# A change to a kernel

A Trainium2 kernel in raw Bass. Each change is traced through the code before it is run; then its result is given, and at the end why.

## The inputs

From the reference program:

~~~python
kernel_name = 'mk_gps_d1_gnn_r8_19b7ab'
~~~

The reference program's inputs, by name, type and shape:

~~~text
x: float32 [2500, 256]
src: int32 [42500]
dst: int32 [42500]
edge_attr_18: float32 [42500, 18]
edge_attr_256: float32 [42500, 256]
edge_attr_54: float32 [42500, 54]
L0_gnn_w_f1a: float32 [54, 64]
L0_gnn_w_f1b: float32 [64, 256]
L0_gnn_w_f2a: float32 [18, 64]
L0_gnn_w_f2b: float32 [64, 256]
L0_gnn_c1_wl: float32 [256, 256]
L0_gnn_c1_bl: float32 [256]
L0_gnn_c1_wr: float32 [256, 256]
L0_gnn_c2_wl: float32 [256, 256]
L0_gnn_c2_bl: float32 [256]
L0_gnn_c2_wr: float32 [256, 256]
L0_gnn_lin1_w: float32 [256, 256]
L0_gnn_lin1_b: float32 [256]
L0_gnn_lin2_w: float32 [256, 256]
L0_gnn_lin2_b: float32 [256]
L0_gnn_cat_w: float32 [512, 256]
L0_gnn_cat_b: float32 [256]
L0_gnn_gn_w: float32 [256]
L0_gnn_gn_b: float32 [256]
L0_gnn_gn_ms: float32 [256]
L0_mix_wq: float32 [256, 256]
L0_mix_bq: float32 [256]
L0_mix_wk: float32 [256, 256]
L0_mix_bk: float32 [256]
L0_mix_wv: float32 [256, 256]
L0_mix_bv: float32 [256]
L0_mix_wo: float32 [256, 256]
L0_mix_bo: float32 [256]
L0_ffn_W_gat: float32 [256, 16]
L0_ffn_att_src: float32 [4, 4]
L0_ffn_att_dst: float32 [4, 4]
L0_ffn_b_gat: float32 [16]
L0_ffn_ln_gamma: float32 [16]
L0_ffn_ln_beta: float32 [16]
L0_ffn_W1: float32 [4, 256, 512]
L0_ffn_b1: float32 [4, 512]
L0_ffn_W2: float32 [4, 512, 256]
L0_ffn_b2: float32 [4, 256]
L0_ffn_edge_index: int32 [2, 131072]
~~~

## The kernel

This version passes the check below. Parts that the changes do not touch are left out, as marked.

~~~python
from contextlib import ExitStack
import numpy as np
import concourse.bass as bass
from concourse import mybir
ALU = mybir.AluOpType
ACT = mybir.ActivationFunctionType
F32 = mybir.dt.float32
BF16 = mybir.dt.bfloat16
I32 = mybir.dt.int32
AX = mybir.AxisListType.X
RMAX = bass.bass_isa.ReduceOp.max
P = 128
N = 2500
C = 256
NB = 125
T = N // NB
NW = 500
NC = N // NW
BW = NW // NB
E1 = 42500
CT = 7
CH = P * CT
NCH = 48
# ... lines 24 to 29 stand in the diff
HEADS, NEXP = 4, 4
HE = HEADS * NEXP
TS = HE + HEADS
TD = 2 * HEADS
# ... lines 34 to 39 stand in the diff
CNT = 52
CCOLS = CNT * ROUNDS
# ... lines 42 to 46 left out
class Steps:
    def __init__(self, eng, sem):
        self.eng, self.sem, self.base, self.k = eng, sem, 0, 0
    def did(self, ins):
        ins.then_inc(self.sem, 1)
        self.k += 1
    def settle(self):
        self.eng.wait_ge(self.sem, self.base + self.k)
    def then(self, ins):
        self.did(ins)
        self.settle()
    def restart(self, base):
        self.base, self.k = base, 0
def build(nc, x, src, dst, ea54, ea256, edges, wf1aT, wf1b, wlrT, lin, catw, vecs,
          wkv, bkv, wq, wo, wgat, atts, attd, bgat, lng, lnb,
          w1, b1, w2, b2, out):
    with ExitStack() as ctx:
        def sb(name, shape, dt=F32):
            return ctx.enter_context(nc.sbuf_tensor(name, shape, dt))
        def sem(name):
            return ctx.enter_context(nc.semaphore(name))
        psum = ctx.enter_context(nc.psum_tensor("psum", [P, 8, 512], F32))
        bank = [psum[:, i, :] for i in range(8)]
        xn_d = nc.dram_tensor("xn_rows", [N, C], F32).ap()
# ... lines 71 to 76 stand in the diff
        ones = sb("ones", [P, P])
        iota = sb("iota", [P, P])
        hmask = sb("hmask", [P, P])
        stats = sb("stats", [P, T, 6])
        mv = sb("mv", [P, T, 2])
# ... lines 82 to 87 stand in the diff
        fbias = sb("fbias", [P, 4])
        srt = sb("srt", [P, 8])
        small = sb("small", [P, 2 * NWIN])
        ared = sb("ared", [P, 2 * NWIN])
        cellf = sb("cellf", [P, 8])
        celli = sb("celli", [P, 8], I32)
# ... lines 94 to 105 left out
        LOW = 20856
        low = sb("low", [P, LOW])
        HIGH = 15400
        high = sb("high", [P, HIGH])
        def cut(buf, off, *shape, dt=None):
            n = int(np.prod(shape))
            v = buf[:, off:off + n]
            if dt is not None:
                v = v.bitcast(dt)
                if dt == BF16:
                    shape = shape[:-1] + (shape[-1] * 2,)
            if len(shape) == 1:
                return v
            names = "abcd"[:len(shape)]
            return v.rearrange(f"p ({' '.join(names)}) -> p {' '.join(names)}",
                               **{c: s for c, s in zip(names[1:], shape[1:])})
# ... lines 122 to 124 left out
        mixT = cut(low, o, 2, N); o += 2 * N
# ... lines 126 to 129 left out
        wf = cut(low, o, C); o += C
        assert o <= LOW
        rows_n = cut(low, 0, T, C)
# ... lines 133 to 150 stand in the diff
        gate = [m[:, :, C:2 * C] for m in msgs]
# ... lines 152 to 159 left out
        HT = cut(high, o, 2, N)
        rows2 = cut(high, o, T, C); o += T * C
# ... lines 162 to 168 left out
        tab = cut(high, o, T, 24); o += T * 24
        td = cut(high, o, T, TD); o += T * TD
# ... lines 171 to 181 left out
        V = cut(high, o, G, TS); o += G * TS
# ... lines 183 to 185 left out
        wg = cut(high, o, 2, 24); o += 48
        attb = cut(high, o, 2 * HE); o += 2 * HE
        mx = cut(high, o, 16); o += 16
# ... lines 189 to 194 stand in the diff
        o = GATS
# ... lines 196 to 213 left out
        assert o <= 4096
# ... lines 215 to 221 stand in the diff
        s_vec = sem("vector_steps")
        s_vec2 = sem("vector_steps_second_half")
        s_mark = sem("waits_passed")
        s_act = sem("scalar_steps")
        s_fold = sem("folds_multiplied")
        s_foldc = sem("folds_copied")
        s_st = sem("stats_ready")
        s_sd = sem("deviation_ready")
        s_xn = sem("rows_normalised")
        s_xnd = sem("rows_stored")
        s_tp = sem("rows_transposed")
# ... lines 233 to 249 stand in the diff
        s_dl = sem("destinations_loaded")
        s_dm = sem("windows_measured")
        s_ar = sem("reduced_over_partitions")
# ... lines 253 to 272 left out
        s_ct = sem("cat_taken")
# ... lines 274 to 279 stand in the diff
        s_w1 = [sem(f"expert_weights_loaded{i}") for i in range(2)]
        s_gl = sem("gat_vectors_loaded")
        s_wg = sem("gat_weights_ready")
        s_tt = sem("tables_multiplied")
# ... lines 284 to 289 stand in the diff
        s_z = sem("logits_ready")
# ... lines 291 to 307 left out
        x_v = x.rearrange("(t p) c -> p t c", p=NB)
# ... lines 309 to 311 left out
        def over(v, *shape):
            return v.unsqueeze(len(shape) - 1).broadcast_to(shape)
# ... lines 314 to 320 stand in the diff
            sp.dma_start(high[0:64, 0:54], wf1aT).then_inc(s_w[0], 16)
            sp.dma_start(high[0:64, 64:64 + C], wf1b).then_inc(s_w[0], 16)
            sp.dma_start(cols[:, 0:2 * CMU], vecs).then_inc(s_w[0], 16)
            sp.dma_start(b1c[:, :], b1).then_inc(s_w[0], 16)
            sp.dma_start(wkv_s, wkv.rearrange("(k p) n -> p k n", p=P)).then_inc(s_w[1], 16)
            sp.dma_start(bkv_s, bkv.partition_broadcast(P)).then_inc(s_w[1], 16)
# ... lines 327 to 350 left out
            sp.dma_start(esrc, edges[0].rearrange("(p c) -> p c", p=P)).then_inc(s_el, 16)
            sp.dma_start(edst, edges[1].rearrange("(p c) -> p c", p=P)).then_inc(s_el, 16)
# ... lines 353 to 359 stand in the diff
            for i, v in enumerate((bgat, lng, lnb)):
                sp.dma_start(bgb[:, HE * i:HE * i + HE], v.partition_broadcast(P)).then_inc(s_gl, 16)
# ... lines 362 to 367 stand in the diff
            sp.dma_start(last[:, 0:TS], tsrc_d[N - 1, :].partition_broadcast(P)).then_inc(s_last, 16)
# ... lines 369 to 382 left out
        def _(pool):
# ... lines 384 to 394 left out
            with pool.Fori(0, npass) as p:
                with pool.Fori(0, NCH // DEPTH) as i:
                    for j in range(DEPTH):
                        pool.wait_ge(s_idx[j], (p * (NCH // DEPTH) + i) * 16 + 16)
                        pool.sem_inc(s_mark, 1)
                        for t in range(CT):
                            pool.indirect_dma_start(
                                gath[j][:, t, :], None, xn_d,
                                bass.IndirectOffsetOnAxis(ap=srci[:, j, t:t + 1], axis=0)).then_inc(s_gath[j], 16)
# ... lines 404 to 410 stand in the diff
                pool.wait_ge(s_ki, r + 1)
                pool.sem_inc(s_mark, 1)
                for t in range(G):
                    pool.indirect_dma_start(GA[:, t, :], None, tsrc_d,
                                            bass.IndirectOffsetOnAxis(ap=sI[:, t:t + 1], axis=0)).then_inc(s_gg, 16)
                    pool.indirect_dma_start(GB[:, t, :], None, tdst_d,
                                            bass.IndirectOffsetOnAxis(ap=dG[:, t:t + 1], axis=0)).then_inc(s_gg, 16)
# ... lines 418 to 422 left out
        def _(pe):
# ... lines 424 to 432 left out
            for b in range(2):
                for mm in range(2):
                    for k in range(2):
                        ins = pe.matmul(bank[5][:, 2 * b + mm:2 * b + mm + 1], linw[:, b, k, P * mm:P * mm + P],
# ... lines 437 to 495 stand in the diff
                pe.wait_ge(s_feat[j % 2], use * 16)
# ... lines 497 to 538 left out
            with pe.Fori(0, NC) as n:
# ... lines 540 to 551 left out
                for mm in range(2):
                    pe.wait_ge(s_ct, n * 2 + (mm + 1))
                    for k in range(4):
# ... lines 555 to 576 stand in the diff
            pe.matmul(bank[7][0:RB, 0:RB], zeros[:, 0:RB], zeros[:, 0:RB], start=True, stop=True,
# ... lines 578 to 618 left out
        def _(act):
# ... lines 620 to 622 left out
            act.sem_inc(s_wcp, 2)
            act.sem_inc(s_acc, 2)
            act.sem_inc(s_wt, 2)
            act.sem_inc(s_sc, 2)
            act.sem_inc(s_cs, 1)
            act.sem_inc(s_yt, 2)
            act.sem_inc(s_y, 2)
            act.sem_inc(s_h2, 4)
# ... lines 631 to 640 stand in the diff
            act.wait_ge(s_fold, 3)
# ... lines 642 to 671 stand in the diff
                with act.Fori(0, NWIN // 2) as i:
                    for w in range(2):
# ... lines 674 to 676 left out
                        act.copy(wsum[w], bank[w]).then_inc(s_wcp, 1)
            act.wait_ge(s_scat, npass * NCH + DEPTH)
            with act.Fori(0, NC) as n:
                act.wait_ge(s_cp, n * 2 + 2)
                for u in range(4):
                    act.wait_ge(s_de, n * 4 + (u + 1))
                    act.activation(L[:, u, :], bank[u][:, 0:NW], ACT.Identity,
                                   bias=fbias[:, u:u + 1]).then_inc(s_da, 1)
# ... lines 685 to 691 stand in the diff
                               accum_out=col(CVAR, mm)).then_inc(s_gs, 1)
# ... lines 693 to 700 stand in the diff
            for e in range(NEXP):
                with act.Fori(0, NC) as n:
                    r = n + e * NC
                    for h in range(2):
                        act.wait_ge(s_y, r * 2 + (h + 1))
                        for mm in range(HM):
                            act.wait_ge(s_h1, r * 8 + (h * 4 + mm + 1))
# ... lines 708 to 716 left out
            act.activation(es[0:NB], es[0:NB], ACT.Exp).then_inc(s_ez, 1)
            act.activation(el[0:NB], el[0:NB], ACT.Exp).then_inc(s_ez, 1)
            act.wait_ge(s_a1, 2)
            act.activation(sd[0:NB, :], sc[0:NB, :, 0], ACT.Sqrt, bias=epsc[0:NB, :]).then_inc(s_ez, 1)
            act.wait_ge(s_a1, 3)
            act.activation(gg[0:NB], gg[0:NB], ACT.Exp).then_inc(s_ez, 1)
        @block.vector
        def _(dve):
# ... lines 725 to 730 stand in the diff
            for g in range(4):
# ... lines 732 to 736 left out
            st.then(dve.tensor_copy(drel[:, :, :], drel[:, :, :].bitcast(I32)))
            st.did(dve.tensor_reduce(small[:, 0:NWIN], drel_w, AX, ALU.min))
# ... lines 739 to 760 stand in the diff
            st.did(TT(drel_w, drel_w, over(ared[:, 0:NWIN], P, NWIN, 2 * CT), ALU.add))
            st.then(TT(small[:, 0:NWIN], ared[:, NWIN:2 * NWIN], ared[:, 0:NWIN], ALU.add))
            st.then(dve.tensor_reduce(cellf[:, 0:1], small[:, 0:NWIN], AX, ALU.max))
# ... lines 764 to 766 left out
            st.did(TS1(basef[:, :], ared[0:1, 0:NWIN], -1.0, None, ALU.mult))
            st.settle()
            dve.tensor_copy(basei[:, :], basef[:, :]).then_inc(s_base, 1)
# ... lines 770 to 786 stand in the diff
            dve.wait_ge(s_kvs, T)
            st.settle()
            for c in range(2):
                st.did(TT(kvbd[:, c, 0, :], bank[6 + c][:, 0:P], hmask[:, :], ALU.mult))
                ins = TS1(kvbd[:, c, 1, :], hmask[:, :], bank[6 + c][:, P:P + 1], None, ALU.mult)
# ... lines 792 to 813 stand in the diff
            halves = (slice(0, 4), slice(4, CT))
            banks = (psum[:, 2:4, :].rearrange("p b (t c) -> p (b t) c", c=C),
                     psum[:, 4:6, :].rearrange("p b (t c) -> p (b t) c", c=C)[:, 0:CT - 4, :])
# ... lines 817 to 857 left out
            v0 = npass * 2 + v0
# ... lines 859 to 874 left out
            dve.wait_ge(s_ar, 2)
# ... lines 876 to 879 left out
            st.then(TS1(cellf[:, 1:3], cellf[:, 1:3], -MAGIC, 1.0, ALU.add, ALU.max))
            st.then(dve.tensor_copy(celli[:, 1:3], cellf[:, 1:3]))
# ... lines 882 to 888 stand in the diff
                st.did(dve.match_replace(ekey, srt[:, :], ekey, 0.0))
                st.then(dve.tensor_copy(kbuf[:, bass.ds(s * 8, 8)], srt[:, :]))
                dve.sem_inc(s_mark, 1)
            with dve.Fori(0, NC) as n:
                st.restart(n * (3 * SORTS) + v0)
                for u in range(4):
# ... lines 895 to 911 stand in the diff
            dve.wait_ge(s_gq, 1)
# ... lines 913 to 951 stand in the diff
            def indices(r):
                st.then(TS1(kI, kbuf[:, bass.ds(r * G, G)], -1.0, None, ALU.add))
# ... lines 954 to 958 left out
                dve.sem_inc(s_ki, 1) if False else None
# ... lines 960 to 991 left out
            v0 = st.k
# ... lines 993 to 1007 left out
            v0 = v0 + ROUNDS * per
# ... lines 1009 to 1013 left out
            v0 = rem * per + v0
# ... lines 1015 to 1116 left out
    out = nc.dram_tensor("out_rows", (N, C), F32, kind="ExternalOutput").ap()
# ... lines 1118 to 1120 left out
~~~

## The check

Each version is built for the chip and then run in the instruction-level simulator with its race detector on. The run must end, and the outputs must be finite and agree with the reference within bounds. A version can fail by a data race, a semaphore race, a deadlock, NaN or inf, wrong values, a read of memory that it has not written, or a refusal by the build. The simulator fills memory that was never written with NaN and refuses most reads of bytes that still belong to an earlier tile.

## Change 1, to the kernel above

~~~diff
--- before.py
+++ after.py
@@ -24,6 +24,7 @@
 WIN = 128
 NWIN = NCH // 2
 DEPTH = 3
+KV = 4
 BODY = 12
 E2 = 131072
 EC = E2 // P
@@ -34,6 +35,7 @@
 G = 6
 HG = 3
 ROUNDS = NC * NEXP
+SAFE = 16.0
 SORTS = 4
 KCAP = EC + 8
 RB = 50
@@ -71,6 +73,7 @@
         tsrc_d = nc.dram_tensor("source_rows", [N, TS], F32).ap()
         tdst_d = nc.dram_tensor("dest_rows", [N, TD], F32).ap()
         agg_d = nc.dram_tensor("counts", [RB, RB], F32).ap()
+        smax_d = nc.dram_tensor("segment_maxima", [N, HEADS], F32).ap()
         x_rows = sb("x_rows", [P, T, C])
         xT = sb("xT", [P, 2, N])
         ident = sb("ident", [P, P])
@@ -82,6 +85,8 @@
         sd = sb("sd", [P, T])
         rs = sb("rs", [P, T])
         epsc = sb("epsc", [P, 1])
+        tinyc = sb("tinyc", [P, 1])
+        gsum = sb("gsum", [P, 2, NC])
         NCOL = 14
         cols = sb("cols", [P, 2 * NCOL])
         b1c = sb("b1c", [P, NEXP * HM])
@@ -133,18 +138,24 @@
         m = T * C
         wkv_s = cut(low, m, 2, 512); m += 1024
         bkv_s = cut(low, m, 512); m += 512
-        kraw = cut(low, m, 2, C); m += 512
-        kexp = cut(low, m, 2, C); m += 512
-        vrow = cut(low, m, 2, 2, P + 1); m += 4 * (P + 1)
+        kraw = cut(low, m, KV, C); m += KV * C
+        kexp = cut(low, m, KV, C); m += KV * C
+        vrow = cut(low, m, KV, 2, P + 1); m += KV * 2 * (P + 1)
         kvbd = cut(low, m, 2, 2, P); m += 512
         assert m <= 4 * HTW
         m = 0
         qraw = cut(low, m, 2, NW); m += 2 * NW
+        qrel = cut(low, m, 2, NW); m += 2 * NW
         qexp = cut(low, m, 2, NW); m += 2 * NW
         nrm = cut(low, m, 2, NW); m += 2 * NW
         att = cut(low, m, 2, NW); m += 2 * NW
         assert m <= T * C
         Y = cut(low, 0, T, NEXP, C)
+        smt = cut(low, 0, N, HEADS)
+        smf = cut(low, 0, N * HEADS)
+        smr = cut(low, N * HEADS, N * HEADS)
+        smo = cut(low, N * HEADS, N)
+        niota = cut(low, N * HEADS + N, N)
         o = 0
         msgs = [cut(high, o + i * CT * 2 * C, CT, 2 * C) for i in range(DEPTH)]; o += DEPTH * CT * 2 * C
         gath = [m[:, :, 0:C] for m in msgs]
@@ -189,6 +200,14 @@
         mall = cut(high, o, 16); o += 16
         GATS = o
         o = 4096
+        ssrc = cut(high, o, EC, dt=I32); o += EC
+        sdst = cut(high, o, EC, dt=I32); o += EC
+        sidx = cut(high, o, 1, dt=I32); o += 1
+        sdf = cut(high, o, 1); o += 1
+        srow = cut(high, o, TS); o += TS
+        srel = cut(high, o, HEADS); o += HEADS
+        smx = cut(high, o, T, HEADS); o += T * HEADS
+        o = 4096
         hid = [cut(high, o + i * HM * HALF, HM, HALF) for i in range(2)]; o += 2 * HM * HALF
         outer = [cut(high, o + i * HG * T * TS, HG, T, TS) for i in range(2)]; o += 2 * HG * T * TS
         assert o <= 4096 + T * C, o
@@ -215,7 +234,7 @@
         def col(i, mm):
             return cols[:, 2 * i + mm:2 * i + mm + 1]
         (CBL1, CBL2, CLB1, CLB2, CCAT, CGW, CGB, CGM, CBQ, CBO, CMU, CA, CBB, CVAR) = range(NCOL)
-        s_x = sem("x_loaded")
+        s_x = [sem(f"x_loaded{g}") for g in range(NC)]
         s_w = [sem(f"weights_loaded{i}") for i in range(3)]
         s_cst = sem("constants_made")
         s_pool = sem("pool_steps")
@@ -233,17 +252,16 @@
         s_tc = sem("transposes_copied")
         s_kv = sem("kv_multiplied")
         s_kvu = sem("kv_taken")
-        s_km = sem("k_clipped")
+        s_km = sem("k_biased")
         s_ke = sem("k_exponent")
         s_pk = sem("k_feature_ready")
         s_kvs = sem("kv_summed")
         s_bd = sem("kv_masked")
         s_q = sem("q_multiplied")
-        s_qr = sem("q_taken")
-        s_qm = sem("q_clipped")
         s_qe = sem("q_exponent")
         s_pq = sem("q_feature_ready")
         s_qn = sem("attention_multiplied")
+        s_nr = sem("normaliser_taken")
         s_at = sem("attention_normalised")
         s_wo = sem("mix_multiplied")
         s_mix = sem("mix_taken")
@@ -274,6 +292,8 @@
         s_gs = sem("graphnorm_squares")
         s_gv = sem("graphnorm_steps")
         s_gq = sem("graphnorm_root")
+        s_gn = sem("graphnorm_applied")
+        s_gc = sem("graphnorm_coefficients")
         s_yT = sem("sum_by_feature_ready")
         s_yb = sem("sum_transposed")
         s_x1 = sem("sum_rows_ready")
@@ -284,6 +304,15 @@
         s_tm = sem("logits_reduced")
         s_tb = sem("tables_ready")
         s_ts = sem("tables_stored")
+        s_wide = sem("span_compared")
+        s_se = sem("slow_edges_loaded")
+        s_sv = sem("slow_vector_steps")
+        s_si = sem("slow_sources_ready")
+        s_sg = sem("slow_sources_gathered")
+        s_sm = sem("slow_maxima_by_partition")
+        s_sr = sem("slow_maxima_reduced")
+        s_sd2 = sem("slow_maxima_stored")
+        s_sl = sem("slow_maxima_loaded")
         s_last = sem("last_source_loaded")
         s_ki = sem("round_indices_ready")
         s_gg = sem("round_gathered")
@@ -314,7 +343,7 @@
         @block.sync
         def _(sp):
             for g in range(NC):
-                sp.dma_start(x_rows[0:NB, BW * g:BW * g + BW, :], x_v[:, BW * g:BW * g + BW, :]).then_inc(s_x, 16)
+                sp.dma_start(x_rows[0:NB, BW * g:BW * g + BW, :], x_v[:, BW * g:BW * g + BW, :]).then_inc(s_x[g], 16)
             sp.dma_start(drel[:, :, :].bitcast(I32), dst.rearrange("c p t -> p c t")).then_inc(s_dl, 16)
             sp.dma_start(wlr, wlrT.rearrange("w (k p) n -> p w k n", p=P)).then_inc(s_w[0], 16)
             sp.dma_start(linw, lin.rearrange("b (k p) n -> p b k n", p=P)).then_inc(s_w[0], 16)
@@ -353,7 +382,7 @@
             for e in range(2):
                 sp.dma_start(W1s[e], w1[e].rearrange("(k p) n -> p k n", p=P)).then_inc(s_w1[e], 16)
                 sp.dma_start(W2s[e], w2[e].rearrange("(k p) n -> p k n", p=P)).then_inc(s_w1[e], 16)
-            sp.wait_ge(s_yT, 1)
+            sp.wait_ge(s_yT, NC)
             sp.dma_start(wg[:, :, 0:HE], wgat.rearrange("(k p) n -> p k n", p=P)).then_inc(s_gl, 16)
             sp.dma_start(attb[:, 0:HE], atts.partition_broadcast(P)).then_inc(s_gl, 16)
             sp.dma_start(attb[:, HE:2 * HE], attd.partition_broadcast(P)).then_inc(s_gl, 16)
@@ -362,6 +391,15 @@
             sp.dma_start(b2b, b2.rearrange("e c -> (e c)").partition_broadcast(P)).then_inc(s_gl, 16)
             sp.wait_ge(s_tb, 1)
             sp.dma_start(tsrc_d.rearrange("(t p) c -> p t c", p=NB), tab[0:NB, :, 0:TS]).then_inc(s_ts, 16)
+            sp.wait_ge(s_wide, 1)
+            wide = sp.value_load(celli[0:1, 3:4], min_val=0, max_val=1)
+            with sp.If(wide):
+                sp.dma_start(ssrc, edges[0].rearrange("(p c) -> p c", p=P)).then_inc(s_se, 16)
+                sp.dma_start(sdst, edges[1].rearrange("(p c) -> p c", p=P)).then_inc(s_se, 16)
+                sp.wait_ge(s_sr, 1)
+                sp.dma_start(smax_d.rearrange("n h -> (n h)").unsqueeze(0), smr[0:1, :]).then_inc(s_sd2, 16)
+                sp.wait_ge(s_sd2, 16)
+                sp.dma_start(smx[0:NB], smax_d.rearrange("(t p) h -> p t h", p=NB)).then_inc(s_sl, 16)
             sp.wait_ge(s_tb, 2)
             sp.dma_start(tdst_d.rearrange("(t p) c -> p t c", p=NB), td[0:NB]).then_inc(s_ts, 16)
             sp.wait_ge(s_ts, 32)
@@ -404,7 +442,18 @@
             pool.wait_ge(s_dm, 2)
             pool.partition_all_reduce(ared[:, 0:1], small[:, 0:1], P, RMAX).then_inc(s_ar, 1)
             pool.wait_ge(s_tm, 1)
-            pool.partition_all_reduce(mall[0:NB, 0:4], mx[0:NB, 0:4], NB, RMAX).then_inc(s_ar, 1)
+            pool.partition_all_reduce(mall[:, 0:8], mx[:, 0:8], P, RMAX).then_inc(s_ar, 1)
+            pool.wait_ge(s_wide, 1)
+            wide = pool.value_load(celli[0:1, 3:4], min_val=0, max_val=1)
+            with pool.If(wide):
+                pool.wait_ge(s_ts, 16)
+                with pool.Fori(0, EC) as c:
+                    pool.wait_ge(s_si, c + 1)
+                    pool.sem_inc(s_mark, 1)
+                    pool.indirect_dma_start(srow, None, tsrc_d,
+                                            bass.IndirectOffsetOnAxis(ap=sidx, axis=0)).then_inc(s_sg, 16)
+                pool.wait_ge(s_sm, 1)
+                pool.partition_all_reduce(smr, smf, P, RMAX).then_inc(s_sr, 1)
             pool.wait_ge(s_ts, 32)
             rem = pool.value_load(celli[0:1, 2:3], min_val=1, max_val=(EC - G * ROUNDS) // G + 1)
             def gathers(r):
@@ -437,59 +486,69 @@
                                         col(CBL1 + b, k), start=(k == 0), stop=(k == 1))
             ins.then_inc(s_fold, 1)
             pe.wait_ge(s_cst, 1)
-            def turn_rows(rows, ready0, used0):
-                for g in range(NC):
-                    pe.wait_ge(s_xn, ready0 + BW * (g + 1))
-                    for k in range(2):
-                        u = used0 + 2 * g + k
-                        if u >= 4:
-                            pe.wait_ge(s_tc, u - 3)
-                        for b in range(BW):
-                            ins = pe.transpose(bank[u % 4][:, NB * b:NB * b + NB],
-                                               rows[0:NB, BW * g + b, P * k:P * k + P], ident[0:NB, 0:NB])
-                        ins.then_inc(s_tp, 1)
+            def turn_rows(rows, g, ready, used, banks):
+                pe.wait_ge(s_xn, ready + BW * (g + 1))
+                for k in range(2):
+                    u = used + 2 * g + k
+                    if 2 * g + k >= len(banks):
+                        pe.wait_ge(s_tc, u - len(banks) + 1)
+                    for b in range(BW):
+                        ins = pe.transpose(banks[(2 * g + k) % len(banks)][:, NB * b:NB * b + NB],
+                                           rows[0:NB, BW * g + b, P * k:P * k + P], ident[0:NB, 0:NB])
+                    ins.then_inc(s_tp, 1)
             pe.wait_ge(s_foldc, 2)
-            turn_rows(rows_n, 0, 0)
+            for g in range(NC):
+                turn_rows(rows_n, g, 0, 0, bank[0:4])
             pe.wait_ge(s_w[1], 16 * 5)
             def kv_sum(t):
                 pe.wait_ge(s_pk, t + 1)
                 for c in range(2):
-                    ins = pe.matmul(bank[6 + c][:, 0:P + 1], kraw[0:NB, t % 2, P * c:P * c + P],
-                                    vrow[0:NB, t % 2, c, :], start=(t == 0), stop=(t == T - 1))
+                    ins = pe.matmul(bank[6 + c][:, 0:P + 1], kexp[0:NB, t % KV, P * c:P * c + P],
+                                    vrow[0:NB, t % KV, c, :], start=(t == 0), stop=(t == T - 1))
                 ins.then_inc(s_kvs, 1)
+            pe.wait_ge(s_foldc, 3)
             for t in range(T):
-                pe.wait_ge(s_tc, 2 * (t // BW) + 2)
-                if t >= 2:
-                    pe.wait_ge(s_kvu, t - 1)
-                else:
-                    pe.wait_ge(s_foldc, 3)
+                pe.wait_ge(s_tc, 2 * NC if t >= 2 else 2)
+                if t >= KV:
+                    pe.wait_ge(s_kvu, t - KV + 1)
                 for k in range(2):
-                    ins = pe.matmul(bank[4 + t % 2][0:NB, :], xT[:, k, NB * t:NB * t + NB], wkv_s[:, k, :],
+                    ins = pe.matmul(bank[(4, 5, 2, 3)[t % KV]][0:NB, :], xT[:, k, NB * t:NB * t + NB], wkv_s[:, k, :],
                                     start=(k == 0), stop=(k == 1))
                 ins.then_inc(s_kv, 1)
-                if t >= 1:
-                    kv_sum(t - 1)
+                if t >= 2:
+                    kv_sum(t - 2)
+            kv_sum(T - 2)
             kv_sum(T - 1)
-            pe.wait_ge(s_tc, 2 * NC)
-            with pe.Fori(0, NC) as n:
+            def queries(n):
                 for c in range(2):
                     for k in range(2):
                         ins = pe.matmul(bank[c][:, 0:NW], wq_s[:, k, P * c:P * c + P], xT[:, k, bass.ds(n * NW, NW)],
                                         start=(k == 0), stop=(k == 1))
                     ins.then_inc(s_q, 1)
-                pe.wait_ge(s_bd, 1)
+            def attend(n):
                 for c in range(2):
-                    pe.wait_ge(s_pq, n * 2 + c + 1)
+                    pe.wait_ge(s_pq, n * 2 + (c + 1))
+                    pe.wait_ge(s_at, n * 2 + (c + 1))
                     pe.matmul(bank[2 + 2 * c][:, 0:NW], kvbd[:, c, 0, :], qraw[:, c, :], start=True, stop=True)
                     pe.matmul(bank[3 + 2 * c][:, 0:NW], kvbd[:, c, 1, :], qraw[:, c, :],
                               start=True, stop=True).then_inc(s_qn, 1)
-                pe.wait_ge(s_at, n * 2 + 2)
+            def mix(n):
+                pe.wait_ge(s_at, n * 2 + 4)
+                pe.wait_ge(s_mix, n * 2 + 2)
                 for mm in range(2):
                     for k in range(2):
                         ins = pe.matmul(bank[6 + mm][:, 0:NW], wo_s[:, k, P * mm:P * mm + P], att[:, k, :],
                                         start=(k == 0), stop=(k == 1))
                     ins.then_inc(s_wo, 1)
-            pe.wait_ge(s_mix, 2 * NC)
+            queries(0)
+            pe.wait_ge(s_bd, 1)
+            with pe.Fori(0, NC - 1) as n:
+                attend(n)
+                queries(n + 1)
+                mix(n)
+            attend(NC - 1)
+            mix(NC - 1)
+            pe.wait_ge(s_mix, 2 * NC + 2)
             pe.wait_ge(s_base, 1)
             npass = pe.value_load(celli[0:1, 0:1], min_val=1, max_val=N // WIN + 1)
             def filters(q, use, j):
@@ -555,22 +614,33 @@
                         ins = pe.matmul(bank[4 + mm][:, 0:NW], cat[:, k, P * mm:P * mm + P], L[:, k, :],
                                         start=(k == 0), stop=(k == 3))
                     ins.then_inc(s_cp, 1)
-            pe.wait_ge(s_yT, 1)
-            for t in range(T):
-                if t >= 4:
-                    pe.wait_ge(s_x1, t - 3)
-                for k in range(2):
-                    ins = pe.transpose(bank[t % 4][0:NB, P * k:P * k + P], mixT[:, k, NB * t:NB * t + NB], ident[:, :])
-                ins.then_inc(s_yb, 1)
-            pe.wait_ge(s_x1, T)
-            turn_rows(rows2, T, 2 * NC)
-            pe.wait_ge(s_tc, 4 * NC)
-            pe.wait_ge(s_wg, 1)
-            for t in range(T):
-                for k in range(2):
-                    ins = pe.matmul(bank[4][0:NB, 24 * t:24 * t + 24], xT[:, k, NB * t:NB * t + NB], wg[:, k, :],
-                                    start=(k == 0), stop=(k == 1))
-            ins.then_inc(s_tt, 1)
+            def turn_back(g):
+                pe.wait_ge(s_yT, g + 1)
+                for t in range(BW * g, BW * g + BW):
+                    if t >= 4:
+                        pe.wait_ge(s_x1, t - 3)
+                    for k in range(2):
+                        ins = pe.transpose(bank[t % 4][0:NB, P * k:P * k + P], mixT[:, k, NB * t:NB * t + NB],
+                                           ident[:, :])
+                    ins.then_inc(s_yb, 1)
+            def table(g):
+                pe.wait_ge(s_tc, 2 * NC + 2 * g + 2)
+                for t in range(BW * g, BW * g + BW):
+                    for k in range(2):
+                        ins = pe.matmul(bank[4][0:NB, 24 * t:24 * t + 24], xT[:, k, NB * t:NB * t + NB], wg[:, k, :],
+                                        start=(k == 0), stop=(k == 1))
+                return ins
+            pe.wait_ge(s_ct, 2 * NC + 2)
+            turn_back(0)
+            for g in range(1, NC + 1):
+                if g < NC:
+                    turn_back(g)
+                turn_rows(rows2, g - 1, T, 2 * NC, bank[5:8])
+                if g == 2:
+                    pe.wait_ge(s_wg, 1)
+                if g >= 2:
+                    table(g - 2)
+            table(NC - 1).then_inc(s_tt, 1)
             pe.wait_ge(s_zero, 1)
             pe.matmul(bank[6][0:NB, 0:T * TS], zeros[:, 0:NB], zeros[:, 0:T * TS], start=True, stop=True,
                       skip_group_check=True)
@@ -631,10 +701,13 @@
             act.sem_inc(s_da, 4)
             act.sem_inc(s_ct, 2)
             act.sem_inc(s_cp, 2)
-            act.sem_inc(s_qn, 2)
-            def deviation(k):
-                act.wait_ge(s_st, k)
-                act.activation(sd[0:NB, :], mv[0:NB, :, 1], ACT.Sqrt, bias=epsc[0:NB, :]).then_inc(s_sd, 1)
+            act.sem_inc(s_at, 2)
+            act.sem_inc(s_mix, 2)
+            act.sem_inc(s_nr, 2)
+            def deviation(k, g):
+                b = slice(BW * g, BW * g + BW)
+                act.wait_ge(s_st, NC * k + g + 1)
+                act.activation(sd[0:NB, b], mv[0:NB, b, 1], ACT.Sqrt, bias=epsc[0:NB, :]).then_inc(s_sd, 1)
             act.wait_ge(s_fold, 1)
             act.wait_ge(s_fz, 1)
             act.copy(wf[0:54, :], bank[0][0:54, 0:C]).then_inc(s_foldc, 1)
@@ -642,30 +715,48 @@
             for w in range(4):
                 ins = act.copy(fw[:, w, :, :].rearrange("p a b -> p (a b)"), bank[1 + w])
             ins.then_inc(s_foldc, 1)
-            deviation(1)
-            def turned(used0):
-                for g in range(NC):
-                    for k in range(2):
-                        u = used0 + 2 * g + k
-                        act.wait_ge(s_tp, u + 1)
-                        act.copy(xT[:, k, NW * g:NW * g + NW], bank[u % 4][:, 0:NW]).then_inc(s_tc, 1)
-            turned(0)
+            def turned(g, used, banks):
+                for k in range(2):
+                    act.wait_ge(s_tp, used + 2 * g + k + 1)
+                    act.copy(xT[:, k, NW * g:NW * g + NW],
+                             banks[(2 * g + k) % len(banks)][:, 0:NW]).then_inc(s_tc, 1)
+            deviation(0, 0)
+            for g in range(NC):
+                if g + 1 < NC:
+                    deviation(0, g + 1)
+                turned(g, 0, bank[0:4])
             for t in range(T):
                 act.wait_ge(s_km, t + 1)
-                act.activation(kexp[0:NB, t % 2, :], kexp[0:NB, t % 2, :], ACT.Exp).then_inc(s_ke, 1)
+                act.activation(kexp[0:NB, t % KV, :], kraw[0:NB, t % KV, :], ACT.Exp)
+                act.activation(kraw[0:NB, t % KV, :], kraw[0:NB, t % KV, :], ACT.Relu).then_inc(s_ke, 1)
             act.wait_ge(s_xnd, 16 * NC)
-            with act.Fori(0, NC) as n:
-                act.wait_ge(s_qn, n * 2 + 2)
+            def query_parts(n):
                 for c in range(2):
                     act.wait_ge(s_q, n * 2 + (c + 1))
-                    act.activation(qraw[:, c, :], bank[c][:, 0:NW], ACT.Identity, bias=col(CBQ, c)).then_inc(s_qr, 1)
+                    act.wait_ge(s_pq, n * 2 + c)
+                    act.activation(qexp[:, c, :], bank[c][:, 0:NW], ACT.Exp, bias=col(CBQ, c))
+                    act.activation(qrel[:, c, :], bank[c][:, 0:NW], ACT.Relu, bias=col(CBQ, c)).then_inc(s_qe, 1)
+            def normaliser(n):
                 for c in range(2):
-                    act.wait_ge(s_qm, n * 2 + (c + 1))
-                    act.activation(qexp[:, c, :], qexp[:, c, :], ACT.Exp).then_inc(s_qe, 1)
+                    act.wait_ge(s_qn, n * 2 + (c + 1))
+                    act.wait_ge(s_at, n * 2 + (c + 1))
+                    act.activation(nrm[:, c, :], bank[3 + 2 * c][:, 0:NW], ACT.Identity,
+                                   bias=tinyc[:, :]).then_inc(s_nr, 1)
+            def mixed(n):
                 for mm in range(2):
                     act.wait_ge(s_wo, n * 2 + (mm + 1))
                     act.activation(mixT[:, mm, bass.ds(n * NW, NW)], bank[6 + mm][:, 0:NW], ACT.Identity,
                                    bias=col(CBO, mm)).then_inc(s_mix, 1)
+            for c in range(2):
+                act.wait_ge(s_q, c + 1)
+                act.activation(qexp[:, c, :], bank[c][:, 0:NW], ACT.Exp, bias=col(CBQ, c))
+                act.activation(qrel[:, c, :], bank[c][:, 0:NW], ACT.Relu, bias=col(CBQ, c)).then_inc(s_qe, 1)
+            with act.Fori(0, NC - 1) as n:
+                normaliser(n)
+                query_parts(n + 1)
+                mixed(n)
+            normaliser(NC - 1)
+            mixed(NC - 1)
             act.wait_ge(s_base, 1)
             npass = act.value_load(celli[0:1, 0:1], min_val=1, max_val=N // WIN + 1)
             with act.Fori(0, npass) as p:
@@ -685,7 +776,7 @@
                 for mm in range(2):
                     act.wait_ge(s_cp, n * 2 + (mm + 3))
                     act.activation(HT[:, mm, bass.ds(n * NW, NW)], bank[4 + mm][:, 0:NW], ACT.Identity,
-                                   bias=col(CCAT, mm)).then_inc(s_ct, 1)
+                                   bias=col(CCAT, mm), accum_out=gsum[:, mm, bass.ds(n, 1)]).then_inc(s_ct, 1)
             act.wait_ge(s_gv, 1)
             for mm in range(2):
                 act.activation(hT[:, mm, 0:N], HT[:, mm, :], ACT.Square, bias=col(CMU, mm),
@@ -693,8 +784,17 @@
             act.wait_ge(s_gs, 2)
             act.activation(cols[:, 2 * CVAR:2 * CVAR + 2], cols[:, 2 * CVAR:2 * CVAR + 2], ACT.Sqrt,
                            bias=epsc[:, :], scale=1.0 / N).then_inc(s_gq, 1)
-            deviation(2)
-            turned(2 * NC)
+            act.wait_ge(s_gc, 1)
+            for g in range(NC):
+                for mm in range(2):
+                    v = HT[:, mm, NW * g:NW * g + NW]
+                    ins = act.activation(v, v, ACT.Identity, bias=col(CBB, mm), scale=col(CA, mm))
+                ins.then_inc(s_gn, 1)
+            deviation(1, 0)
+            for g in range(NC):
+                if g + 1 < NC:
+                    deviation(1, g + 1)
+                turned(g, 2 * NC, bank[5:8])
             def exponents(r):
                 act.wait_ge(s_z, r + 1)
                 act.activation(ez, z, ACT.Exp).then_inc(s_ez, 1)
@@ -725,6 +825,7 @@
             st = Steps(dve, s_vec)
             TT, TS1, STT = dve.tensor_tensor, dve.tensor_scalar, dve.scalar_tensor_tensor
             st.did(dve.memset(epsc[:, :], EPS))
+            st.did(dve.memset(tinyc[:, :], 1e-6))
             st.did(dve.memset(hmask[:, :], 0.0))
             st.did(dve.memset(vrow[:, :, :, P:P + 1], 1.0))
             st.settle()
@@ -739,22 +840,26 @@
             dve.tensor_reduce(small[:, NWIN:2 * NWIN], drel_w, AX, ALU.max)
             st.settle()
             dve.tensor_scalar(small[:, 0:NWIN], small[:, 0:NWIN], -1.0, None, ALU.mult).then_inc(s_dm, 1)
-            def normalise(rows, out_rows, k):
-                for t in range(T):
-                    if k == 0:
-                        dve.wait_ge(s_x, 16 * (t // BW + 1)) if t % BW == 0 and False else None
+            def measure(rows, g):
+                for t in range(BW * g, BW * g + BW):
                     st.did(dve.bn_stats(stats[0:NB, t, :], rows[0:NB, t, :]))
                 st.settle()
-                for t in range(T):
+                for t in range(BW * g, BW * g + BW):
                     ins = dve.bn_aggr(mv[0:NB, t, :], stats[0:NB, t, :])
                 ins.then_inc(s_st, 1)
-                dve.wait_ge(s_sd, k + 1)
-                st.then(dve.reciprocal(rs[0:NB, :], sd[0:NB, :]))
-                for t in range(T):
+            def normalise(rows, out_rows, k, g):
+                b = slice(BW * g, BW * g + BW)
+                dve.wait_ge(s_sd, NC * k + g + 1)
+                st.then(dve.reciprocal(rs[0:NB, b], sd[0:NB, b]))
+                for t in range(BW * g, BW * g + BW):
                     TS1(out_rows[0:NB, t, :], rows[0:NB, t, :], mv[0:NB, t, 0:1], rs[0:NB, t:t + 1],
                         ALU.subtract, ALU.mult).then_inc(s_xn, 1)
-            dve.wait_ge(s_x, 16 * NC)
-            normalise(x_rows, rows_n, 0)
+            for g in range(NC):
+                dve.wait_ge(s_x[g], 16)
+                measure(x_rows, g)
+                if g:
+                    normalise(x_rows, rows_n, 0, g - 1)
+            normalise(x_rows, rows_n, 0, NC - 1)
             dve.wait_ge(s_fold, 3)
             TT(fbias[:, :], bank[5][:, 0:4], cols[:, 2 * CLB1:2 * CLB1 + 4], ALU.add).then_inc(s_foldc, 1)
             dve.wait_ge(s_ar, 1)
@@ -770,17 +875,16 @@
             dve.wait_ge(s_w[1], 16 * 5)
             def key_map(t):
                 dve.wait_ge(s_ke, t + 1)
-                STT(kraw[0:NB, t % 2, :], kraw[0:NB, t % 2, :], 0.0, kexp[0:NB, t % 2, :],
-                    ALU.max, ALU.add).then_inc(s_pk, 1)
+                STT(kexp[0:NB, t % KV, :], kexp[0:NB, t % KV, :], 1.0, kraw[0:NB, t % KV, :],
+                    ALU.min, ALU.add).then_inc(s_pk, 1)
             for t in range(T):
                 dve.wait_ge(s_kv, t + 1)
-                if t >= 2:
-                    dve.wait_ge(s_kvs, t - 1)
-                st.did(TT(kraw[0:NB, t % 2, :], bank[4 + t % 2][0:NB, 0:C], bkv_s[0:NB, 0:C], ALU.add))
-                TT(vrow[0:NB, t % 2, :, 0:P], bank[4 + t % 2][0:NB, C:2 * C].rearrange("p (c n) -> p c n", c=2),
+                if t >= KV:
+                    dve.wait_ge(s_kvs, t - KV + 1)
+                i = (4, 5, 2, 3)[t % KV]
+                TT(kraw[0:NB, t % KV, :], bank[i][0:NB, 0:C], bkv_s[0:NB, 0:C], ALU.add).then_inc(s_km, 1)
+                TT(vrow[0:NB, t % KV, :, 0:P], bank[i][0:NB, C:2 * C].rearrange("p (c n) -> p c n", c=2),
                    bkv_s[0:NB, C:2 * C].rearrange("p (c n) -> p c n", c=2), ALU.add).then_inc(s_kvu, 1)
-                st.settle()
-                TS1(kexp[0:NB, t % 2, :], kraw[0:NB, t % 2, :], 0.0, None, ALU.min).then_inc(s_km, 1)
                 if t >= 1:
                     key_map(t - 1)
             key_map(T - 1)
@@ -792,22 +896,30 @@
             ins.then_inc(s_bd, 1)
             dve.wait_ge(s_xnd, 16 * NC)
             v0 = st.k
-            with dve.Fori(0, NC) as n:
-                st.restart(n * 4 + v0)
-                for c in range(2):
-                    dve.wait_ge(s_qr, n * 2 + (c + 1))
-                    TS1(qexp[:, c, :], qraw[:, c, :], 0.0, None, ALU.min).then_inc(s_qm, 1)
+            def query_map(n):
                 for c in range(2):
                     dve.wait_ge(s_qe, n * 2 + (c + 1))
-                    STT(qraw[:, c, :], qraw[:, c, :], 0.0, qexp[:, c, :], ALU.max, ALU.add).then_inc(s_pq, 1)
+                    STT(qraw[:, c, :], qexp[:, c, :], 1.0, qrel[:, c, :], ALU.min, ALU.add).then_inc(s_pq, 1)
+            def normalised(n):
+                st.restart(n * 2 + v0)
                 for c in range(2):
-                    dve.wait_ge(s_qn, n * 2 + (c + 3))
-                    st.then(TS1(nrm[:, c, :], bank[3 + 2 * c][:, 0:NW], 1e-6, None, ALU.add))
+                    dve.wait_ge(s_nr, n * 2 + (c + 3))
                     st.then(dve.reciprocal(nrm[:, c, :], nrm[:, c, :]))
+                    dve.wait_ge(s_wo, n * 2)
                     TT(att[:, c, :], bank[2 + 2 * c][:, 0:NW], nrm[:, c, :], ALU.mult).then_inc(s_at, 1)
-            st.restart(v0 + 4 * NC)
+            query_map(0)
+            st.restart(v0)
+            for c in range(2):
+                dve.wait_ge(s_nr, c + 3)
+                st.then(dve.reciprocal(nrm[:, c, :], nrm[:, c, :]))
+                TT(att[:, c, :], bank[2 + 2 * c][:, 0:NW], nrm[:, c, :], ALU.mult).then_inc(s_at, 1)
+            with dve.Fori(1, NC) as n:
+                dve.wait_ge(s_qn, n * 2)
+                query_map(n)
+                normalised(n)
+            st.restart(v0 + 2 * NC)
             npass = dve.value_load(celli[0:1, 0:1], min_val=1, max_val=N // WIN + 1)
-            dve.wait_ge(s_mix, 2 * NC)
+            dve.wait_ge(s_mix, 2 * NC + 2)
             st.then(dve.memset(low[:, 0:4 * HTW], 0.0))
             dve.wait_ge(s_cst, 2)
             v0 = st.base + st.k
@@ -882,7 +994,7 @@
             dve.sem_inc(s_mark, 1)
             srem = dve.value_load(celli[0:1, 1:2], min_val=1, max_val=EC // 8 - SORTS * NC)
             v0 = v0 + st.k
-            def sort_step(s):
+            def sort_step(st, s):
                 st.did(dve.max(srt[:, :], ekey))
                 st.settle()
                 dve.sem_inc(s_mark, 1)
@@ -895,17 +1007,11 @@
                     dve.wait_ge(s_da, n * 4 + (u + 5))
                     STT(L[:, u, :], L[:, u, :], 0.1, L[:, u, :], ALU.mult, ALU.max).then_inc(s_dL, 1)
                 for s in range(SORTS):
-                    sort_step(n * SORTS + s)
+                    sort_step(st, n * SORTS + s)
             v0 = v0 + 3 * SORTS * NC
-            with dve.Fori(0, srem) as s:
-                st.restart(s * 3 + v0)
-                sort_step(s + SORTS * NC)
-            st.restart(srem * 3 + v0)
-            st.settle()
-            dve.sem_inc(s_mark, 1)
-            st = Steps(dve, s_vec2)
+            sk, st = st, Steps(dve, s_vec2)
             dve.wait_ge(s_ct, 2 * NC + 2)
-            st.then(dve.tensor_reduce(cols[:, 2 * CA:2 * CA + 2], HT, AX, ALU.add))
+            st.then(dve.tensor_reduce(cols[:, 2 * CA:2 * CA + 2], gsum[:, :, :], AX, ALU.add))
             STT(cols[:, 2 * CMU:2 * CMU + 2], cols[:, 2 * CA:2 * CA + 2], -1.0 / N, cols[:, 2 * CGM:2 * CGM + 2],
                 ALU.mult, ALU.mult).then_inc(s_gv, 1)
             dve.wait_ge(s_gv, 1)
@@ -913,39 +1019,91 @@
             st.then(dve.reciprocal(cols[:, 2 * CA:2 * CA + 2], cols[:, 2 * CVAR:2 * CVAR + 2]))
             st.then(TT(cols[:, 2 * CA:2 * CA + 2], cols[:, 2 * CA:2 * CA + 2], cols[:, 2 * CGW:2 * CGW + 2], ALU.mult))
             st.then(TT(cols[:, 2 * CBB:2 * CBB + 2], cols[:, 2 * CA:2 * CA + 2], cols[:, 2 * CMU:2 * CMU + 2], ALU.mult))
-            st.then(TT(cols[:, 2 * CBB:2 * CBB + 2], cols[:, 2 * CBB:2 * CBB + 2], cols[:, 2 * CGB:2 * CGB + 2], ALU.add))
-            for mm in range(2):
-                st.did(TS1(HT[:, mm, :], HT[:, mm, :], col(CA, mm), col(CBB, mm), ALU.mult, ALU.add))
-            st.settle()
-            dve.wait_ge(s_mix, 2 * NC)
-            TT(mixT, HT, mixT, ALU.add).then_inc(s_yT, 1)
-            for t in range(T):
-                dve.wait_ge(s_yb, t + 1)
-                TT(x_rows[0:NB, t, :], bank[t % 4][0:NB, 0:C], x_rows[0:NB, t, :], ALU.add).then_inc(s_x1, 1)
-            dve.wait_ge(s_x1, T)
-            dve.wait_ge(s_yT, 1)
-            normalise(x_rows, rows2, 1)
-            dve.wait_ge(s_gl, 16 * 7)
-            for i in range(2):
-                for k in range(2):
-                    st.did(TT(V.rearrange("p a b -> p (a b)")[:, (2 * i + k) * HE:(2 * i + k + 1) * HE], wg[:, k, 0:HE],
-                              attb[:, HE * i:HE * i + HE], ALU.mult))
-            st.settle()
-            for i in range(2):
-                for k in range(2):
-                    ins = dve.tensor_reduce(wg[:, k, HE + 4 * i:HE + 4 * i + 4],
-                                            V.rearrange("p a b -> p (a b)")[:, (2 * i + k) * HE:(2 * i + k + 1) * HE]
-                                            .rearrange("p (h e) -> p h e", h=HEADS), AX, ALU.add)
-            ins.then_inc(s_wg, 1)
+            TT(cols[:, 2 * CBB:2 * CBB + 2], cols[:, 2 * CBB:2 * CBB + 2], cols[:, 2 * CGB:2 * CGB + 2],
+               ALU.add).then_inc(s_gc, 1)
+            for g in range(NC):
+                dve.wait_ge(s_gn, g + 1)
+                v = slice(NW * g, NW * g + NW)
+                TT(mixT[:, :, v], HT[:, :, v], mixT[:, :, v], ALU.add).then_inc(s_yT, 1)
+            def fold_logits():
+                dve.wait_ge(s_gl, 16 * 7)
+                for i in range(2):
+                    for k in range(2):
+                        st.did(TT(V.rearrange("p a b -> p (a b)")[:, (2 * i + k) * HE:(2 * i + k + 1) * HE], wg[:, k, 0:HE],
+                                  attb[:, HE * i:HE * i + HE], ALU.mult))
+                st.settle()
+                for i in range(2):
+                    for k in range(2):
+                        ins = dve.tensor_reduce(wg[:, k, HE + 4 * i:HE + 4 * i + 4],
+                                                V.rearrange("p a b -> p (a b)")[:, (2 * i + k) * HE:(2 * i + k + 1) * HE]
+                                                .rearrange("p (h e) -> p h e", h=HEADS), AX, ALU.add)
+                ins.then_inc(s_wg, 1)
+            for g in range(NC):
+                for t in range(BW * g, BW * g + BW):
+                    dve.wait_ge(s_yb, t + 1)
+                    TT(x_rows[0:NB, t, :], bank[t % 4][0:NB, 0:C], x_rows[0:NB, t, :], ALU.add).then_inc(s_x1, 1)
+                dve.wait_ge(s_x1, BW * (g + 1))
+                measure(x_rows, g)
+                if g == 0:
+                    dve.wait_ge(s_yT, NC)
+                if g:
+                    normalise(x_rows, rows2, 1, g - 1)
+                if g == 1:
+                    fold_logits()
+            normalise(x_rows, rows2, 1, NC - 1)
+            with dve.Fori(0, srem) as s:
+                sk.restart(s * 3 + v0)
+                sort_step(sk, s + SORTS * NC)
+            sk.restart(srem * 3 + v0)
+            sk.settle()
+            dve.sem_inc(s_mark, 1)
             dve.memset(zeros, 0.0).then_inc(s_zero, 1)
             dve.wait_ge(s_tt, 1)
             dve.tensor_copy(tab[0:NB], bank[4][0:NB, 0:24 * T].rearrange("p (t c) -> p t c", t=T)).then_inc(s_tb, 1)
             dve.wait_ge(s_tb, 1)
-            dve.tensor_reduce(mx[0:NB, 0:4], tab[0:NB, :, HE:TS].rearrange("p t h -> p h t"), AX, ALU.max).then_inc(s_tm, 1)
+            st.then(dve.memset(mx, -3e38))
+            st.did(dve.tensor_reduce(mx[0:NB, 0:4], tab[0:NB, :, HE:TS].rearrange("p t h -> p h t"), AX, ALU.max))
+            st.then(dve.tensor_reduce(mx[0:NB, 4:8], tab[0:NB, :, HE:TS].rearrange("p t h -> p h t"), AX, ALU.min))
+            TS1(mx[0:NB, 4:8], mx[0:NB, 4:8], -1.0, None, ALU.mult).then_inc(s_tm, 1)
             st.did(dve.tensor_copy(td[0:NB, :, 0:4], tab[0:NB, :, TS:24]))
             dve.wait_ge(s_ar, 3)
             st.then(TT(td[0:NB, :, 4:8], tab[0:NB, :, TS:24],
                        mall[0:NB, 0:4].unsqueeze(1).broadcast_to((NB, T, 4)), ALU.add))
+            st.then(TT(mx[:, 8:12], mall[:, 0:4], mall[:, 4:8], ALU.add))
+            st.then(dve.tensor_reduce(cellf[:, 3:4], mx[:, 8:12], AX, ALU.max))
+            st.then(TS1(cellf[:, 3:4], cellf[:, 3:4], SAFE, None, ALU.is_gt))
+            dve.tensor_copy(celli[:, 3:4], cellf[:, 3:4]).then_inc(s_wide, 1)
+            dve.wait_ge(s_wide, 1)
+            dve.sem_inc(s_mark, 1)
+            wide = dve.value_load(celli[0:1, 3:4], min_val=0, max_val=1)
+            with dve.If(wide):
+                sv = Steps(dve, s_sv)
+                sv.did(dve.memset(smf, 0.0))
+                sv.did(dve.tensor_scalar(niota[:, 0:P], iota[:, :], 0.0, None, ALU.add))
+                sv.settle()
+                for b in range(1, -(-N // P)):
+                    w = min(P, N - P * b)
+                    sv.did(TS1(niota[:, P * b:P * b + w], iota[:, 0:w], float(P * b), None, ALU.add))
+                dve.wait_ge(s_se, 32)
+                sv.settle()
+                with dve.Fori(0, EC) as c:
+                    sv.restart(c * (4 + 2 * HEADS) + (1 + -(-N // P)))
+                    sv.settle()
+                    sv.did(dve.tensor_copy(sdf, sdst[:, bass.ds(c, 1)]))
+                    sv.then(dve.tensor_copy(srel[:, 0:1], ssrc[:, bass.ds(c, 1)]))
+                    sv.then(TS1(srel[:, 0:1], srel[:, 0:1], float(N - 1), None, ALU.min))
+                    dve.tensor_copy(sidx, srel[:, 0:1]).then_inc(s_si, 1)
+                    dve.wait_ge(s_sg, c * 16 + 16)
+                    sv.then(TT(srel, srow[:, HE:TS], mall[:, 4:8], ALU.add))
+                    for h in range(HEADS):
+                        sv.then(TS1(smo, niota, sdf, srel[:, h:h + 1], ALU.is_equal, ALU.mult))
+                        sv.then(TT(smt[:, :, h], smt[:, :, h], smo, ALU.max))
+                dve.sem_inc(s_sm, 1)
+                dve.wait_ge(s_sl, 16)
+                sv.restart(EC * (4 + 2 * HEADS) + (1 + -(-N // P)))
+                sv.then(TT(smx[0:NB], smx[0:NB], mall[0:NB, 4:8].unsqueeze(1).broadcast_to((NB, T, 4)), ALU.subtract))
+                sv.then(TT(smx[0:NB], smx[0:NB], tab[0:NB, :, HE:TS], ALU.max))
+                sv.then(TT(td[0:NB, :, 4:8], tab[0:NB, :, TS:24], smx[0:NB], ALU.add))
             STT(td[0:NB, :, 4:8], td[0:NB, :, 4:8], 0.2, td[0:NB, :, 4:8], ALU.mult, ALU.max).then_inc(s_tb, 1)
             dve.wait_ge(s_tb, 2)
             rem = dve.value_load(celli[0:1, 2:3], min_val=1, max_val=(EC - G * ROUNDS) // G + 1)
~~~

### Trace

1. Hunks in order.
 - Constants `KV = 4`, `SAFE = 16.0`; DRAM `smax_d`; `tinyc`, `gsum`.
 - `low`: kraw/kexp/vrow go to KV slots, `qrel` added, slow-path overlays `smt/smr/smo/niota`. `high`: slow-path overlay at 4096.
 - Semaphores: `s_x` a list; `s_qr`, `s_qm` gone; `s_nr`, `s_gn`, `s_gc`, `s_wide` and the slow set added.
 - SP: per-chunk x loads, `s_yT` at NC, `If(wide)`. Pool: reduce over P and 8 columns, `If(wide)`.
 - PE: transposes per chunk, kv on banks 4,5,2,3, rotated attention loop, interleaved back-turn, row-turn and table (bank 4).
 - ACT: pre-increments, chunked deviations, key and query maps, normaliser, `gsum`, graphnorm apply.
 - DVE: chunked normalise, new maps, rotated loop, sort remainder moved, span test, slow path.

2. First normalise. DVE runs measure 0, measure 1, normalise 0, measure 2, and so on; x chunk g waits `s_x[g]` at 16, one DMA per semaphore. ACT runs `deviation(0,0)`, then at g `deviation(0,g+1)` and `turned(g)`. `deviation(0,1)` needs `s_st` 2, issued before normalise 0, so no cycle. Normalise g waits `s_sd` g+1; last g=4 waits 5. Could `s_foldc` 2 be met by the fbias increment? DVE reaches fbias after `s_sd` values that ACT issues behind the fw copies, so the second increment is ACT's.

3. Row turns. First use: u=4 waits `s_tc` 1, u=9 waits 6, four banks. Second use: `used` 10, banks 5..7; index 3 waits 10+3-3+1 = 11, the copy of index 0; index 9 waits 17. Both match.

4. Key/value ring. PE at t=4 rewrites bank 4 after `s_kvu` 1, an increment on the V read that follows the K read on the in-order DVE. Banks 2,3 at t=2,3 follow `s_tc` 10, so the transposes in them are copied. DVE at t=4 waits `s_kvs` 1 before refilling slot 0; ACT overwrites kexp slot 0 only after `s_km` 5, behind that wait. PE's `kv_sum(t-2)` needs `s_pk` t-1, from `key_map(t-2)` in DVE trip t-1, needing `s_kv` t. Last: `kv_sum(18)`, `kv_sum(19)`; `key_map(19)` follows the loop. Values: min(exp(x),1)+relu(x) equals max(x,0)+exp(min(x,0)). The vrow ones column is memset for all four slots.

5. Space there. The kv layout ends at 5120+1024+512+1024+1024+1032+512 = 10248 columns, against `4 * HTW`. HTW is defined in a left-out line; the total cannot be compared, though `hT[:, mm, 0:N]` asks at least 2500. Five query buffers take 5000 of 5120. The tensors added outside, `tinyc` and `gsum`, hold 44 bytes per partition.

6. Rotated attention, counts. ACT adds 2 to `s_at`, `s_mix`, `s_nr` at the start. PE attend n, c waits `s_at` 2n+c+1: n=0 met by the 2; n=1 waits 3, which is trip 0's att c=0, after both readers of banks 2 and 3. mix n waits `s_at` 2n+4 and `s_mix` 2n+2; at n=4, 12 and 10. `att` is rewritten after `s_wo` 2n. `qraw` is rewritten after `s_qn` 2n. `nrm` is rewritten after `s_at` 2n+c+1, the previous product. queries n+1 rewrites banks 0,1 after `s_pq` 2n+2, behind `s_qe`.

7. Does `act.wait_ge(s_pq, n * 2 + c)` close a cycle? For c=1 of n=1 it needs 3, which is `query_map(1)` c=0. That needs `s_qn` 2 and `s_qe` 3, the latter issued just before by ACT, and att of trip 0 done, whose normaliser preceded on ACT. PE's attend(0) does not wait on ACT's later work. No cycle; the wait is only stricter. Trip 4 has the same shape, with `normaliser(4)` and `mixed(4)` after the loop. Steps: two per trip, `restart(n*2+v0)`, end v0+10.

8. Waits removed. `dve.wait_ge(s_mix, 2*NC)` before the mixT sum is gone, but DVE earlier waits 12, which is all ten copies plus 2. PE also uses 12. Other waiters on `s_mix`, if any, are in left-out lines.

9. Graphnorm. gsum gets one column per n and mm; DVE reduces after `s_ct` 12. ACT's Square waits `s_gv`, after that. `s_gc` comes after settled CA and the CBB add. Each chunk's in-place Identity gives HT*CA+CBB; `s_gn` rides on mm=1 in the FIFO engine. `s_yT` reaches 5.

10. rows2 shares HT's start. Could normalise 0 overwrite HT before the sums finish? `dve.wait_ge(s_yT, NC)` at g=0 precedes it, and ACT's chunks were awaited by `s_gn`.

11. Interleave on PE: turn_back 0; turn_back 1, rows 0; turn_back 2, rows 1, `s_wg`, table 0; ... table 4. DVE at g=1 adds t=4..7 (turn_back 1 is ahead), normalises 0, folds logits after SP's seven loads, which need only `s_yT` 5. PE's turn_back 2 needs `s_x1` up to 8, already given. No cycle. Bank 4's earlier contents were read by ACT before `s_ct` 12; each 24-column group closes before the next start, as the Trainium skill's PSUM page asks of groups sharing a bank. Zeroing banks 6,7 follows `s_tc` 20.

12. Sort remainder. `sk` keeps `s_vec`, base v0 advanced by 3*SORTS*NC; `st` counts on `s_vec2`; `measure` and `normalise` use the rebound `st`. Now wg, attb and V are written while ekey is live. The placement of ekey is left out; nothing printed shows an overlap.

13. Span test. mx is memset on all 128 partitions and settled, then rows 0..124 are reduced; `s_tm` comes last. The idle rows' -3e38 loses each maximum. mall 0:8 is written for all partitions; mx 8:12 is the span per head; celli column 3 is written before `s_wide`, which SP, Pool and DVE await before loading.

14. Slow path counts: 21 setup steps = 1+20; per edge 4+8 = 12. smr ends at 20000 of 20856; Pool writes it after `s_sm`, past the last niota read. `s_ts` 16 there is unambiguous, as SP issues tdst only after `s_tb` 2. If not taken, every wait inside is skipped on all three engines.

15. Weighing. No fault follows from the printed lines. The riskiest new access is rows2 over HT, closed by `dve.wait_ge(s_yT, NC)`; next is `att`, closed by `dve.wait_ge(s_wo, n * 2)`. What remains open is the hidden layout (HTW, ekey) and any hidden waiter on the shifted semaphores. The forecast is a pass.

Verdict before the run: it passes the check (chance of passing: 73 in 100).

### Result

The version passed the check.

## Why change 1 passed

A near version deadlocked:

~~~text
DeadlockException: Deadlock detected!
simulate(): machine quiescent with 29 timeline(s) still parked — deadlock:
  core 0 I-1890: parked on SemWait { wait: SyncWait { sync_type: semaphore, id: 179, ant_name: Some("gat_weights_ready"), wait_mode: sem_ge_imm, wait_value: Some(1), wait_reg: None }, receive_overhead_ns: 12 }
  core 0 I-279: parked on SemWait { wait: SyncWait { sync_type: semaphore, id: 182, ant_name: Some("tables_ready"), wait_mode: sem_ge_imm, wait_value: Some(1), wait_reg: None }, receive_overhead_ns: 0 }
[cut]
~~~

From that version to this one (the hunks that bear on the fault; 2 others are left out):

~~~diff
--- before.py
+++ after.py
@@ -637,7 +637,7 @@
                     turn_back(g)
                 turn_rows(rows2, g - 1, T, 2 * NC, bank[5:8])
-                if g == 1:
+                if g == 2:
                     pe.wait_ge(s_wg, 1)
-                else:
+                if g >= 2:
                     table(g - 2)
             table(NC - 1).then_inc(s_tt, 1)
@@ -1026,4 +1026,17 @@
                 v = slice(NW * g, NW * g + NW)
                 TT(mixT[:, :, v], HT[:, :, v], mixT[:, :, v], ALU.add).then_inc(s_yT, 1)
+            def fold_logits():
+                dve.wait_ge(s_gl, 16 * 7)
+                for i in range(2):
+                    for k in range(2):
+                        st.did(TT(V.rearrange("p a b -> p (a b)")[:, (2 * i + k) * HE:(2 * i + k + 1) * HE], wg[:, k, 0:HE],
+                                  attb[:, HE * i:HE * i + HE], ALU.mult))
+                st.settle()
+                for i in range(2):
+                    for k in range(2):
+                        ins = dve.tensor_reduce(wg[:, k, HE + 4 * i:HE + 4 * i + 4],
+                                                V.rearrange("p a b -> p (a b)")[:, (2 * i + k) * HE:(2 * i + k + 1) * HE]
+                                                .rearrange("p (h e) -> p h e", h=HEADS), AX, ALU.add)
+                ins.then_inc(s_wg, 1)
             for g in range(NC):
                 for t in range(BW * g, BW * g + BW):
@@ -1036,23 +1049,13 @@
                 if g:
                     normalise(x_rows, rows2, 1, g - 1)
+                if g == 1:
+                    fold_logits()
             normalise(x_rows, rows2, 1, NC - 1)
             with dve.Fori(0, srem) as s:
                 sk.restart(s * 3 + v0)
-                sort_step(s + SORTS * NC)
+                sort_step(sk, s + SORTS * NC)
             sk.restart(srem * 3 + v0)
             sk.settle()
             dve.sem_inc(s_mark, 1)
-            dve.wait_ge(s_gl, 16 * 7)
-            for i in range(2):
-                for k in range(2):
-                    st.did(TT(V.rearrange("p a b -> p (a b)")[:, (2 * i + k) * HE:(2 * i + k + 1) * HE], wg[:, k, 0:HE],
-                              attb[:, HE * i:HE * i + HE], ALU.mult))
-            st.settle()
-            for i in range(2):
-                for k in range(2):
-                    ins = dve.tensor_reduce(wg[:, k, HE + 4 * i:HE + 4 * i + 4],
-                                            V.rearrange("p a b -> p (a b)")[:, (2 * i + k) * HE:(2 * i + k + 1) * HE]
-                                            .rearrange("p (h e) -> p h e", h=HEADS), AX, ALU.add)
-            ins.then_inc(s_wg, 1)
             dve.memset(zeros, 0.0).then_inc(s_zero, 1)
             dve.wait_ge(s_tt, 1)
~~~

The place most easily broken is the interleaved PE loop. PE is one in-order stream in this code, so a wait on `s_wg` holds back every later `turn_back`. DVE must therefore reach `ins.then_inc(s_wg, 1)` without needing any transpose behind that wait.

Here `fold_logits()` runs at DVE's `g == 1`, after `normalise(x_rows, rows2, 1, 0)`. By then DVE has used `s_yb` only up to 8, from `turn_back(0)` and `turn_back(1)`. PE waits at `g == 2`, after `turn_back(2)` and the row turns of chunk 1, which need `s_xn` 28 from DVE's work just after the fold. Nothing the fold awaits lies behind PE's wait.

In the near version PE waited at `g == 1`, while DVE folded only after all five chunks and the sort remainder. DVE's chunk 2 needed `s_yb` 9, which `turn_back(2)` gives, behind that wait. The message shows `gat_weights_ready` parked at 1; that this is PE is likely. The wait on `tables_ready` is downstream: `s_tb` follows `s_tt`, which PE never reached. Moving PE's wait to `g == 2` alone would still have held back `turn_back(3)`; the early fold is what breaks the cycle (not run). The rule comes from the code's wait order.

On a chip. No chip run of this version is shown, and a pass in the simulator leaves that open.

The trace in hindsight. The forecast was right. Step 11 decided it: it lists PE's order with `s_wg` after the row turns of chunk 1, and notes that DVE folds at g=1 after needing only `turn_back` 1, with `s_x1` 8 already given for `turn_back` 2. That is the cycle the near version ran into. Steps 5, 8 and 12 left `HTW`, other `s_mix` waiters and the place of `ekey` to left-out lines; the result shows no failure from them in this run. Step 14's taken branch is supported by reading only; the result does not say whether the branch ran.

To carry over. When a loop over chunks is interleaved across engines and one engine gains a wait inside it, list what the signalling engine must consume before its increment, and check that none of it is issued behind that wait.
